# A change to a kernel

A Trainium2 kernel in Tile. Each change is traced through the code before it is run; then its result is given, and at the end why.

## The inputs

From the reference program:

~~~python
kernel_name = 'mk_gps_d1_gnn_r16_cd2c35'
~~~

The reference program's inputs, by name, type and shape:

~~~text
x: float32 [625, 1024]
src: int32 [20000]
dst: int32 [20000]
L0_gnn_W_self0: float32 [1024, 1024]
L0_gnn_W_neigh0: float32 [1024, 1024]
L0_gnn_b0: float32 [1024]
L0_gnn_W_self1: float32 [1024, 1024]
L0_gnn_W_neigh1: float32 [1024, 1024]
L0_gnn_b1: float32 [1024]
L0_mix_Wq: float32 [1024, 1024]
L0_mix_Wk: float32 [1024, 1024]
L0_mix_Wv: float32 [1024, 1024]
L0_mix_Wo: float32 [1024, 1024]
L0_mix_bo: float32 [1024]
L0_ffn_router_w: float32 [1024, 8]
L0_ffn_w1: float32 [8, 1024, 1024]
L0_ffn_w2: float32 [8, 1024, 1024]
L0_ffn_shared_gate_up: float32 [1024, 2048]
L0_ffn_shared_down: float32 [1024, 1024]
L0_ffn_shared_gate_w: float32 [1024, 1]
~~~

## The kernel

This version passes the check below. Lines that stand in the diff are not repeated here, as marked.

~~~python
from contextlib import ExitStack
import concourse.bass as bass
import concourse.tile as tile
from concourse import mybir
from concourse.bass import ds
from concourse._compat import with_exitstack
from concourse.masks import make_identity
F32 = mybir.dt.float32
F32R = mybir.dt.float32r
F16 = mybir.dt.float16
BF16 = mybir.dt.bfloat16
I32 = mybir.dt.int32
U32 = mybir.dt.uint32
AF = mybir.ActivationFunctionType
ALU = mybir.AluOpType
AX = mybir.AxisListType
N = 625
T = 125
NT = N // T
NP = N + 1
D = 1024
KT = D // 128
E = 20000
EC = E // T
GC = 32
HW = 313
NE = 8
CAP = 256
OVB = 6
ROWS = NE * CAP + OVB * 128
PARTS = ((0, 314), (314, 312))
EPS = 1e-5
MAGIC = 1.5 * 2.0 ** 23
@with_exitstack
def gps_layer(ctx: ExitStack, tc: tile.TileContext, x, src, dst,
              ws0, wn0, b0, ws1, wn1, b1, wq, wk, wv, wo, bo,
              router_w, w1, w2, sgu, sdown, sgw, out):
    nc = tc.nc
    const = ctx.enter_context(tc.tile_pool(name="const", bufs=1))
    big = ctx.enter_context(tc.tile_pool(name="big", bufs=6))
    wts = ctx.enter_context(tc.tile_pool(name="wts", bufs=3))
    tmp = ctx.enter_context(tc.tile_pool(name="tmp", bufs=3))
    small = ctx.enter_context(tc.tile_pool(name="small", bufs=4))
    psum = ctx.enter_context(tc.tile_pool(name="psum", bufs=8, space=bass.MemoryType.PSUM))
    dram = ctx.enter_context(tc.tile_pool(name="dram", bufs=1, space=bass.MemoryType.DRAM))
    def slot_t(name, dt=F32R):
        t = big.tile([128, KT, NP], dt, name=name, tag="big")
        return t
    def slot_n(name, dt=F32):
        t = big.tile([128, NT, D], dt, name=name, tag="big")
        return t
    def bank(name="ps"):
        return psum.tile([128, 512], F32, name=name, tag="ps")
    def split(srcap, hi, lo):
# ... lines 55 to 61 stand in the diff
        def add(self, ap):
            self.todo.append(ap)
# ... lines 64 to 78 stand in the diff
            lo = wts.tile([128, D], F32R, name="wlo", tag="wlo")
            split(r, hi, lo)
            b = ap.shape[2]
            return (hi.rearrange("p (a b) -> p a b", b=b), lo.rearrange("p (a b) -> p a b", b=b))
    st = Stream(3)
    def cols_ap(w, o):
# ... lines 85 to 90 stand in the diff
    def add_ts(w):
        for half in range(2):
# ... lines 93 to 100 stand in the diff
    add_ts(wn1)
    add_ts(ws1)
    for o in range(KT):
# ... lines 104 to 114 stand in the diff
                c = slice(t * T, (t + 1) * T)
                for k in range(2):
                    kt = 2 * u + k
                    f = first and kt == 0
                    s = last and kt == KT - 1
# ... lines 120 to 127 stand in the diff
                s = last and kt == KT - 1
# ... lines 129 to 134 stand in the diff
    nc.gpsimd.iota(iota, pattern=[[1, N]], base=0, channel_multiplier=0,
                   allow_small_or_imprecise_dtypes=True)
    ones = const.tile([128, 128], F32, name="ones")
    nc.vector.memset(ones, 1.0)
    eps = const.tile([128, 1], F32, name="eps")
    nc.vector.memset(eps, EPS)
    mid = const.tile([128, 1], F32, name="mid")
    nc.vector.memset(mid, -2000.0 / 4096.0)
    edges = const.tile([128, 2, EC], I32, name="edges")
    nc.sync.dma_start(edges[:T, 0, :], src.rearrange("(p c) -> p c", c=EC))
# ... lines 145 to 156 stand in the diff
            nc.vector.bn_stats(stt[:T, h, :], xt[:, h * 512:(h + 1) * 512])
        mv = small.tile([128, 2], F32, name="mv")
        nc.vector.bn_aggr(mv[:T], stt[:T])
        a = small.tile([128, 1], F32, name="lna")
        nc.vector.tensor_scalar(a[:T], mv[:T, 1:2], EPS, None, op0=ALU.add)
        y = small.tile([128, 1], F32, name="lny")
        nc.scalar.activation(y[:T], a[:T], AF.Sqrt)
        nc.vector.reciprocal(y[:T], y[:T])
        z = small.tile([128, 1], F32, name="lnz")
        nc.vector.scalar_tensor_tensor(z[:T], y[:T], y[:T, 0:1], a[:T], op0=ALU.mult, op1=ALU.mult)
        nc.vector.tensor_scalar(z[:T], z[:T], -0.5, 1.5, op0=ALU.mult, op1=ALU.add)
        nc.vector.tensor_mul(y[:T], y[:T], z[:T])
        nc.vector.tensor_scalar(yt, xt, mv[:T, 0:1], y[:T, 0:1], op0=ALU.subtract, op1=ALU.mult)
    def to_t(nat, t, hi, lo):
        for g in range(2):
            ps = bank("pst").rearrange("p (a b) -> p a b", b=128)
            for k in range(4):
                kt = 4 * g + k
                nc.tensor.transpose(ps[:, k, :T], nat[:, kt * 128:(kt + 1) * 128], ident[:T, :T])
            split(ps[:, :, :T], hi[:, 4 * g:4 * g + 4, t * T:(t + 1) * T],
                  lo[:, 4 * g:4 * g + 4, t * T:(t + 1) * T])
    def pad(*tiles):
        for t in tiles:
            nc.vector.memset(t[:, :, N:NP].bitcast(F32), 0.0)
    def recip(dsttile, a, scratch):
        nc.vector.reciprocal(dsttile, a)
        nc.vector.scalar_tensor_tensor(scratch, dsttile, -1.0, a, op0=ALU.mult, op1=ALU.mult)
        nc.vector.tensor_scalar(scratch, scratch, 2.0, None, op0=ALU.add)
        nc.vector.tensor_mul(dsttile, dsttile, scratch)
    xnh, xnl = slot_t("xnh"), slot_t("xnl")
    pad(xnh, xnl)
    for t in range(NT):
        xt = tmp.tile([128, D], F32, name="xt", tag="tmp")
        nc.sync.dma_start(xt[:T], x[t * T:(t + 1) * T, :])
        layernorm(xt[:T], xt[:T])
        to_t(xt[:T], t, xnh, xnl)
    at_ctx = ExitStack()
    atp = at_ctx.enter_context(tc.tile_pool(name="atp", bufs=1))
    ath = atp.tile([128, NT, NP], F32R, name="ath")
    atl = atp.tile([128, NT, NP], F32R, name="atl")
# ... lines 197 to 265 stand in the diff
    nc.gpsimd.memset(cbd, 0.0)
    for o in range(KT):
        ps = bank("psc")
        for t in range(NT):
            c = slice(o * 128, (o + 1) * 128)
            nc.tensor.matmul(ps[:, :128], knat[:T, t, c], vnat[:T, t, c], start=t == 0, stop=t == NT - 1)
# ... lines 272 to 296 stand in the diff
            n = min(n, N - c0)
            ps = bank("psa")
            nc.tensor.matmul(ps[:, :n], cbd[:, o, :], qt[:, o, c0:c0 + n], start=True, stop=True)
            split(ps[:, :n], aoh[:, o, c0:c0 + n], aol[:, o, c0:c0 + n])
    bsum = const.tile([128, D], F32, name="bsum", tag="shared")
    btmp = tmp.tile([128, D], F32, name="btmp", tag="tmp")
    nc.gpsimd.dma_start(bsum[:T], b1[None, :].to_broadcast([T, D]))
    nc.gpsimd.dma_start(btmp[:T], bo[None, :].to_broadcast([T, D]))
    nc.gpsimd.tensor_add(bsum[:T], bsum[:T], btmp[:T])
    accd = dram.tile([N, D], F32, name="accd")
    for half in range(2):
        hs = slice(half * 512, (half + 1) * 512)
        accs = [bank("pso") for _ in range(NT)]
        ts_half(aoh, aol, accs)
        for t in range(NT):
            xr = tmp.tile([128, 512], F32, name="xr", tag="tmp")
            nc.gpsimd.dma_start(xr[:T], x[t * T:(t + 1) * T, hs])
            nc.gpsimd.tensor_add(xr[:T], xr[:T], bsum[:T, hs])
            nc.vector.tensor_add(xr[:T], accs[t][:T, :], xr[:T])
            nc.gpsimd.dma_start(accd[t * T:(t + 1) * T, hs], xr[:T])
    xsd = dram.tile([ROWS, D], F32, name="xsd")
    ysd = dram.tile([ROWS, D], F32, name="ysd")
    zt = const.tile([128, 256], F32, name="zt")
    nc.gpsimd.memset(zt, 0.0)
    zrows = [(xsd, r) for r in range(0, ROWS, 256)] + [(ysd, r) for r in range(NE * CAP, ROWS, 256)]
    for buf, r in zrows:
        nc.gpsimd.dma_start(buf[r:r + 256, :].rearrange("(p a) (c d) -> p (a c) d", p=128, d=256),
                            zt[:, None, :].to_broadcast([128, 8, 256]))
    b0n = const.tile([KT, 128], F32, name="b0n")
    nc.gpsimd.dma_start(b0n, b0.rearrange("(k p) -> k p", p=128))
    b0t = const.tile([128, KT], F32, name="b0t")
    psb = bank("psb")
    nc.tensor.transpose(psb[:, :KT], b0n, ident[:KT, :KT])
    nc.vector.tensor_copy(b0t, psb[:, :KT])
    def neighbours(xh, xl, gh, gl):
        for half in range(2):
            hs = slice(half * 512, (half + 1) * 512)
            accs = [bank("psg") for _ in range(NT)]
            ts_half(xh, xl, accs)
            for t in range(NT):
                split(accs[t][:T, :], gh[:T, t, hs], gl[:T, t, hs])
    g0h, g0l = slot_n("g0h", F32R), slot_n("g0l", F32R)
    neighbours(xnh, xnl, g0h, g0l)
    hth, htl = slot_t("hth"), slot_t("htl")
    pad(hth, htl)
    for o in range(KT):
        accs = [bank("psh") for _ in PARTS]
        ws_tile(xnh, xnl, accs, PARTS, last=False)
        fo = slice(o * 128, (o + 1) * 128)
        for (c0, n), ps in zip(PARTS, accs):
            c = slice(c0, c0 + n)
            for s in range(NT):
                nc.tensor.matmul(ps[:, :n], g0h[:T, s, fo], ath[:T, s, c], start=False, stop=False)
                nc.tensor.matmul(ps[:, :n], g0h[:T, s, fo], atl[:T, s, c], start=False, stop=False)
                nc.tensor.matmul(ps[:, :n], g0l[:T, s, fo], ath[:T, s, c], start=False, stop=s == NT - 1)
            n = min(n, N - c0)
            c = slice(c0, c0 + n)
            hr = tmp.tile([128, 314], F32, name="hr", tag="tmp")
            nc.scalar.activation(hr[:, :n], ps[:, :n], AF.Relu, bias=b0t[:, o:o + 1])
            split(hr[:, :n], hth[:, o, c], htl[:, o, c])
    g1h, g1l = slot_n("g1h", F32R), slot_n("g1l", F32R)
    neighbours(hth, htl, g1h, g1l)
    x2 = slot_n("x2")
    for half in range(2):
        hs = slice(half * 512, (half + 1) * 512)
        accs = [bank("psx") for _ in range(NT)]
        ts_half(hth, htl, accs, last=False)
        for t in range(NT):
            c = slice(t * T, (t + 1) * T)
            ps = accs[t][:T, :]
            for s in range(NT):
                nc.tensor.matmul(ps, ath[:T, s, c], g1h[:T, s, hs], start=False, stop=False)
                nc.tensor.matmul(ps, atl[:T, s, c], g1h[:T, s, hs], start=False, stop=False)
                nc.tensor.matmul(ps, ath[:T, s, c], g1l[:T, s, hs], start=False, stop=s == NT - 1)
            nc.gpsimd.dma_start(x2[:T, t, hs], accd[c, hs])
            nc.vector.tensor_add(x2[:T, t, hs], ps, x2[:T, t, hs])
    at_ctx.close()
    xfh, xfl = slot_t("xfh"), slot_t("xfl")
    pad(xfh, xfl)
    late = ctx.enter_context(tc.tile_pool(name="late", bufs=1))
    rwf = late.tile([128, KT, 10], F32, name="rwf")
    nc.gpsimd.memset(rwf, 0.0)
    nc.gpsimd.dma_start(rwf[:, :, 0:NE], router_w.rearrange("(k p) e -> p k e", p=128))
    nc.gpsimd.dma_start(rwf[:, :, NE:NE + 1], sgw.rearrange("(k p) e -> p k e", p=128))
# ... lines 381 to 398 stand in the diff
    e256 = late.tile([128, NE], F32, name="e256")
    nc.vector.tensor_scalar(e256, it8, float(CAP), None, op0=ALU.mult)
    onesb = late.tile([128, 128], BF16, name="onesb")
    nc.vector.memset(onesb, 1.0)
    before = late.tile([128, 128], BF16, name="before")
    jp = late.tile([128, 128], F32, name="jp")
    nc.gpsimd.iota(jp, pattern=[[1, 128]], base=0, channel_multiplier=-1,
                   allow_small_or_imprecise_dtypes=True)
    nc.vector.tensor_scalar(before, jp, 0.0, None, op0=ALU.is_gt)
    def rt(name, *shape, dt=F32):
        return late.tile([128, *shape], dt, name=name)
    bc = lambda ap, n: ap[:, :, None].to_broadcast([T, NT, n])
    b8 = lambda ap: ap[:, None, :].to_broadcast([T, NT, NE])
    lg = rt("lg", NT, 10)
    nc.vector.tensor_copy(lg[:T], psr[:T])
    pm, pq, pscr = rt("pm", NT), rt("pq", NT), rt("pscr", NT)
    prob = rt("prob", NT, NE)
    nc.vector.reduce_max(pm[:T], lg[:T, :, :NE], axis=AX.X)
    nc.vector.tensor_tensor(prob[:T], lg[:T, :, :NE], bc(pm[:T], NE), op=ALU.subtract)
    nc.scalar.activation(prob[:T], prob[:T], AF.Exp)
    nc.vector.reduce_sum(pm[:T], prob[:T], axis=AX.X)
    recip(pq[:T], pm[:T], pscr[:T])
    nc.vector.tensor_tensor(prob[:T], prob[:T], bc(pq[:T], NE), op=ALU.mult)
    sg = rt("sg", NT)
    nc.scalar.activation(sg[:T], lg[:T, :, NE], AF.Sigmoid)
    top = rt("top", NT, 8)
    topi = rt("topi", NT, 8, dt=U32)
    for t in range(NT):
        nc.vector.max(top[:T, t, :], prob[:T, t, :])
        nc.vector.max_index(topi[:T, t, :], top[:T, t, :], prob[:T, t, :])
    tif = rt("tif", NT, 2)
    nc.vector.tensor_copy(tif[:T], topi[:T, :, 0:2])
    oh = [rt(f"oh{k}", NT, NE) for k in range(2)]
    for k in range(2):
        nc.vector.tensor_tensor(oh[k][:T], b8(it8[:T]), bc(tif[:T, :, k], NE), op=ALU.is_equal)
    hot = rt("hot", NT, NE, dt=BF16)
    nc.vector.tensor_add(hot[:T], oh[0][:T], oh[1][:T])
    psn = bank("psn").rearrange("p (t e) -> p t e", e=NE)
    for t in range(NT + 1):
        for s in range(min(t, NT)):
            nc.tensor.matmul(psn[:, t, :] if t == NT else psn[:T, t, :],
                             onesb[:T, :] if t == NT else onesb[:T, :T], hot[:T, s, :],
                             start=s == 0, stop=t == NT and s == NT - 1)
        if t < NT:
            nc.tensor.matmul(psn[:T, t, :], before[:T, :T], hot[:T, t, :], start=t == 0, stop=True)
    rk = rt("rk", NT + 1, NE)
    nc.vector.tensor_copy(rk[:T], psn[:T, :NT + 1, :])
    cnt = rk[:T, NT, :]
    ovn, ovt = rt("ovn", NE), rt("ovt", NE)
    nc.vector.tensor_scalar(ovn[:T], cnt, float(CAP), None, op0=ALU.is_gt)
    for m in range(1, 3):
        nc.vector.scalar_tensor_tensor(ovn[:T], cnt, float(CAP + 128 * m), ovn[:T], op0=ALU.is_gt, op1=ALU.add)
    ovb = rt("ovb", NE + 1)
    nc.vector.memset(ovb, 0.0)
    for e in range(NE):
        nc.vector.tensor_add(ovb[:T, e + 1:e + 2], ovb[:T, e:e + 1], ovn[:T, e:e + 1])
    nc.vector.tensor_scalar(ovt[:T], ovb[:T, :NE], 128.0, float(NE * CAP - CAP), op0=ALU.mult, op1=ALU.add)
    nc.vector.tensor_sub(ovt[:T], ovt[:T], e256[:T])
    sm, sl = rt("sm", NT, NE), rt("sl", NT, NE)
    nc.vector.tensor_scalar(sm[:T], rk[:T, :NT, :], float(CAP), None, op0=ALU.is_ge)
    nc.vector.tensor_tensor(sm[:T], sm[:T], b8(ovt[:T]), op=ALU.mult)
    nc.vector.tensor_add(sm[:T], sm[:T], rk[:T, :NT, :])
    nc.vector.tensor_tensor(sm[:T], sm[:T], b8(e256[:T]), op=ALU.add)
    slot = [rt(f"slot{k}", NT, dt=I32) for k in range(2)]
    slf = rt("slf", NT)
    for k in range(2):
        nc.vector.tensor_mul(sl[:T], sm[:T], oh[k][:T])
        nc.vector.reduce_sum(slf[:T], sl[:T], axis=AX.X)
        nc.vector.tensor_copy(slot[k][:T], slf[:T])
    oe, oi = rt("oe", OVB), rt("oi", OVB + 1, dt=I32)
    for j in range(OVB):
        nc.vector.tensor_scalar(ovn[:1], ovb[:1, 1:], float(j), None, op0=ALU.is_le)
        nc.vector.reduce_sum(oe[:1, j:j + 1], ovn[:1], axis=AX.X)
    nc.vector.tensor_scalar(oi[:1, :OVB], oe[:1], float(NE - 1), None, op0=ALU.min)
    nc.vector.tensor_copy(oi[:1, OVB:], ovb[:1, NE:])
    for t in range(NT):
# ... lines 475 to 518 stand in the diff
            for u in range(4):
                wh, wl = nxt()
                for b in range(blocks):
                    c = slice(b * 128, (b + 1) * 128)
                    for k in range(2):
                        kt = 2 * u + k
                        nc.tensor.matmul(accs[b], he[:, 0, kt, c], wh[:, k, :], start=kt == 0, stop=False)
                        nc.tensor.matmul(accs[b], he[:, 0, kt, c], wl[:, k, :], start=False, stop=False)
                        nc.tensor.matmul(accs[b], he[:, 1, kt, c], wh[:, k, :], start=False, stop=kt == KT - 1)
            for b in range(blocks):
# ... lines 529 to 554 stand in the diff
            nc.gpsimd.indirect_dma_start(
                out=ys[k][:T, t, :], out_offset=None, in_=ysd[:, :],
                in_offset=bass.IndirectOffsetOnAxis(ap=slot[k][:T, t:t + 1], axis=0))
    for half in range(2):
        hs = slice(half * 512, (half + 1) * 512)
        accs = [bank("psz") for _ in range(NT)]
        ts_half(sth, stl, accs)
        for t in range(NT):
            o = x2[:T, t, hs]
            for k in range(2):
                nc.vector.scalar_tensor_tensor(o, ys[k][:T, t, hs], top[:T, t, k:k + 1], o, op0=ALU.mult, op1=ALU.add)
            nc.vector.scalar_tensor_tensor(o, accs[t][:T, :], sg[:T, t:t + 1], o, op0=ALU.mult, op1=ALU.add)
            nc.sync.dma_start(out[t * T:(t + 1) * T, hs], o)
_INS = ['x', 'src', 'dst', 'L0_gnn_W_self0', 'L0_gnn_W_neigh0', 'L0_gnn_b0', 'L0_gnn_W_self1',
        'L0_gnn_W_neigh1', 'L0_gnn_b1', 'L0_mix_Wq', 'L0_mix_Wk', 'L0_mix_Wv', 'L0_mix_Wo', 'L0_mix_bo',
        'L0_ffn_router_w', 'L0_ffn_w1', 'L0_ffn_w2', 'L0_ffn_shared_gate_up', 'L0_ffn_shared_down',
        'L0_ffn_shared_gate_w']
_OUTS = [((N, D), 'float32')]
def kernel(**inputs):
    import numpy as _np
    import concourse.bacc as _bacc
    import concourse.tile as _tile
    from concourse import mybir as _mybir
    from concourse.bass_utils import run_bass_kernel_spmd as _run
    nc = _bacc.Bacc("TRN2", target_bir_lowering=False, num_devices=1)
    arrays, args = {}, []
    for name in _INS:
        a = _np.ascontiguousarray(inputs[name])
        arrays[f"in_{name}_dram"] = a
        args.append(nc.dram_tensor(f"in_{name}_dram", a.shape, _mybir.dt.from_np(a.dtype), kind="ExternalInput").ap())
    for i, (shape, dtype) in enumerate(_OUTS):
        dt = _mybir.dt.from_np(_np.dtype(dtype))
        args.append(nc.dram_tensor(f"out_{i}_dram", shape, dt, kind="ExternalOutput").ap())
    with _tile.TileContext(nc) as tc:
        gps_layer(tc, *args)
    r = _run(nc, [arrays], core_ids=[0])
    got = tuple(r.results[0][f"out_{i}_dram"] for i in range(len(_OUTS)))
    return got[0]
~~~

## The check

Each version is built for the chip and then run in the instruction-level simulator with its race detector on. The run must end, and the outputs must be finite and agree with the reference within bounds. A version can fail by a data race, a semaphore race, a deadlock, NaN or inf, wrong values, a read of memory that it has not written, or a refusal by the build. The simulator fills memory that was never written with NaN and refuses most reads of bytes that still belong to an earlier tile. Tile gives a tile its slot at its first write; tiles of one tag take their slots in the order in which the code first writes them, while other ready work may be reordered; a deadlock over slots is found when the kernel is built.

## Change 1, to the kernel above

~~~diff
--- before.py
+++ after.py
@@ -55,7 +55,8 @@
         nc.scalar.copy(hi, srcap)
         nc.vector.tensor_sub(lo, srcap, hi.bitcast(F32))
     class Stream:
-        def __init__(self, ahead):
+        def __init__(self, ahead, pool=wts, tag="wraw"):
+            self.pool, self.tag, self.ready = pool, tag, []
             self.todo, self.loaded, self.ahead, self.raw = [], 0, ahead, {}
             self.used = 0
             self.stop = None
@@ -64,15 +65,17 @@
         def load(self, upto):
             while self.loaded < min(upto, len(self.todo), self.stop or upto):
                 ap = self.todo[self.loaded]
-                r = wts.tile([128, D], F32, name="wraw", tag="wraw")
+                r = self.pool.tile([128, D], F32, name="wraw", tag=self.tag)
                 v = r.rearrange("p (a b) -> p a b", b=ap.shape[2])
                 nc.sync.dma_start(v, ap)
                 self.raw[self.loaded] = r
                 self.loaded += 1
         def next(self):
+            if self.ready:
+                return self.ready.pop(0)
             i = self.used
             self.used += 1
-            self.load(i + self.ahead)
+            self.load(max(i + self.ahead, i + 1))
             ap = self.todo[i]
             r = self.raw.pop(i)
             hi = wts.tile([128, D], F32R, name="whi", tag="whi")
@@ -85,6 +88,9 @@
         return w.rearrange("(k p) n -> p k n", p=128)[:, :, o * 128:(o + 1) * 128]
     def rows_ap(w, half, u):
         return w.rearrange("(k p) n -> p k n", p=128)[:, 2 * u:2 * u + 2, half * 512:(half + 1) * 512]
+    def pair_aps(w):
+        v = w.rearrange("(k p) n -> p k n", p=128)
+        return [v[:, 4 * g:4 * g + 4, q * 256:(q + 1) * 256] for q in range(4) for g in range(2)]
     def add_ws(w, base=0):
         for o in range(KT):
             st.add(cols_ap(w, base + o))
@@ -93,8 +99,8 @@
             for u in range(4):
                 st.add(rows_ap(w, half, u))
     add_ws(wk)
+    add_ts(wq)
     add_ts(wv)
-    add_ts(wq)
     add_ts(wo)
     add_ts(wn0)
     add_ws(ws0)
@@ -104,11 +110,12 @@
         st.add(cols_ap(sgu, o))
         st.add(cols_ap(sgu, KT + o))
     for e in range(NE):
-        add_ws(w1[e])
+        for a in pair_aps(w1[e]):
+            st.add(a)
         add_ts(w2[e])
     st.stop = len(st.todo)
     add_ts(sdown)
-    def ts_half(xh, xl, accs, first=True, last=True):
+    def ts_half(xh, xl, accs, first=True, last=True, step=None):
         for u in range(4):
             wh, wl = st.next()
             for t in range(NT):
@@ -120,8 +127,10 @@
                     nc.tensor.matmul(accs[t][:T, :], xh[:, kt, c], wh[:, k, :], start=f, stop=False)
                     nc.tensor.matmul(accs[t][:T, :], xh[:, kt, c], wl[:, k, :], start=False, stop=False)
                     nc.tensor.matmul(accs[t][:T, :], xl[:, kt, c], wh[:, k, :], start=False, stop=s)
-    def ws_tile(xh, xl, accs, parts, last=True):
-        wh, wl = st.next()
+            if step:
+                step(u)
+    def ws_tile(xh, xl, accs, parts, last=True, w=None, step=None):
+        wh, wl = w or st.next()
         for kt in range(KT):
             for (c0, n), ps in zip(parts, accs):
                 c = slice(c0, c0 + n)
@@ -129,6 +138,8 @@
                 nc.tensor.matmul(ps[:, :n], wh[:, kt, :], xh[:, kt, c], start=kt == 0, stop=False)
                 nc.tensor.matmul(ps[:, :n], wh[:, kt, :], xl[:, kt, c], start=False, stop=False)
                 nc.tensor.matmul(ps[:, :n], wl[:, kt, :], xh[:, kt, c], start=False, stop=s)
+            if step:
+                step()
     ident = const.tile([128, 128], F32, name="ident")
     make_identity(nc, ident)
     iota = const.tile([128, N], F16, name="iota")
@@ -145,12 +156,12 @@
     nc.sync.dma_start(edges[:T, 1, :], dst.rearrange("(p c) -> p c", c=EC))
     srcf = const.tile([128, EC], F32, name="srcf")
     dstf = const.tile([128, EC], F32, name="dstf")
-    dval = const.tile([128, EC], F32, name="dval")
+    sval = const.tile([128, EC], F32, name="sval")
     nc.vector.tensor_copy(srcf[:T], edges[:T, 0, :])
     nc.vector.tensor_copy(dstf[:T], edges[:T, 1, :])
-    nc.vector.tensor_scalar(dval[:T], dstf[:T], float(HW), None, op0=ALU.is_ge)
-    nc.vector.scalar_tensor_tensor(dstf[:T], dval[:T], -float(HW), dstf[:T], op0=ALU.mult, op1=ALU.add)
-    nc.vector.tensor_scalar(dval[:T], dval[:T], 4095.0, 1.0, op0=ALU.mult, op1=ALU.add)
+    nc.vector.tensor_scalar(sval[:T], srcf[:T], float(HW), None, op0=ALU.is_ge)
+    nc.vector.scalar_tensor_tensor(srcf[:T], sval[:T], -float(HW), srcf[:T], op0=ALU.mult, op1=ALU.add)
+    nc.vector.tensor_scalar(sval[:T], sval[:T], 4095.0, 1.0, op0=ALU.mult, op1=ALU.add)
     def layernorm(xt, yt):
         stt = small.tile([128, 2, 6], F32, name="bnst")
         for h in range(2):
@@ -197,69 +208,118 @@
     araw = slot_n("araw")
     NH = 10
     hotb = big.tile([128, NH, N + HW], F16, name="hotb", tag="big")
-    for g in range(EC // GC):
-        pa = [bank("pa") for _ in range(NT)]
-        for c in range(GC):
-            e = g * GC + c
-            ohs, ohd = hotb[:, e % NH, :N], hotb[:, e % NH, N:]
-            nc.vector.tensor_scalar(ohs[:T], iota[:T], srcf[:T, e:e + 1], None, op0=ALU.is_equal)
-            nc.vector.tensor_scalar(ohd[:T], iota[:T, :HW], dstf[:T, e:e + 1], dval[:T, e:e + 1],
-                                    op0=ALU.is_equal, op1=ALU.mult)
-            for s in range(NT):
-                nc.tensor.matmul(pa[s][:T, :HW], ohs[:T, s * T:(s + 1) * T], ohd[:T],
-                                 start=c == 0, stop=c == GC - 1)
-        for s in range(NT):
-            ct = tmp.tile([128, 2, HW], F32, name="ct", tag="tmp")
-            c1, c0 = ct[:T, 0, :], ct[:T, 1, :]
-            nc.scalar.activation(c1, pa[s][:T, :HW], AF.Identity, bias=mid[:T], scale=2.0 ** -12)
-            nc.gpsimd.tensor_scalar(c1, c1, MAGIC, MAGIC, op0=ALU.add, op1=ALU.subtract)
-            a0, a1 = araw[:T, s, :HW], araw[:T, s, HW:NP]
-            if g == 0:
-                nc.vector.scalar_tensor_tensor(a0, c1, -4096.0, pa[s][:T, :HW], op0=ALU.mult, op1=ALU.add)
-                nc.gpsimd.tensor_copy(a1, c1)
-            else:
-                nc.vector.scalar_tensor_tensor(c0, c1, -4096.0, pa[s][:T, :HW], op0=ALU.mult, op1=ALU.add)
-                nc.gpsimd.tensor_add(a0, a0, c0)
-                nc.gpsimd.tensor_add(a1, a1, c1)
-    dinv = tmp.tile([128, NP], F32, name="dinv", tag="tmp")
-    for c0, n in PARTS:
-        ps = bank("psd")
-        for s in range(NT):
-            nc.tensor.matmul(ps[:, :n], ones[:T, :], araw[:T, s, c0:c0 + n], start=s == 0, stop=s == NT - 1)
-        dg = tmp.tile([128, 2, 314], F32, name="dg", tag="tmp")
-        nc.vector.tensor_scalar(dg[:, 0, :n], ps[:, :n], 1.0, None, op0=ALU.max)
-        recip(dinv[:, c0:c0 + n], dg[:, 0, :n], dg[:, 1, :n])
-    for s in range(NT):
-        nc.vector.tensor_mul(araw[:T, s, :NP], araw[:T, s, :NP], dinv[:T])
-        split(araw[:T, s, :NP], ath[:T, s, :], atl[:T, s, :])
+    def count_edges():
+        for g in range(EC // GC):
+            pa = [bank("pa") for _ in range(NT)]
+            for c in range(GC):
+                e = g * GC + c
+                ohd, ohs = hotb[:, e % NH, :N], hotb[:, e % NH, N:]
+                nc.vector.tensor_scalar(ohd[:T], iota[:T], dstf[:T, e:e + 1], None, op0=ALU.is_equal)
+                nc.vector.tensor_scalar(ohs[:T], iota[:T, :HW], srcf[:T, e:e + 1], sval[:T, e:e + 1],
+                                        op0=ALU.is_equal, op1=ALU.mult)
+                for j in range(NT):
+                    nc.tensor.matmul(pa[j][:T, :HW], ohd[:T, j * T:(j + 1) * T], ohs[:T],
+                                     start=c == 0, stop=c == GC - 1)
+                if c < GC - 1:
+                    yield
+            for j in range(NT):
+                ct = tmp.tile([128, 2, HW], F32, name="ct", tag="tmp")
+                c1, c0 = ct[:T, 0, :], ct[:T, 1, :]
+                nc.scalar.activation(c1, pa[j][:T, :HW], AF.Identity, bias=mid[:T], scale=2.0 ** -12)
+                nc.gpsimd.tensor_scalar(c1, c1, MAGIC, MAGIC, op0=ALU.add, op1=ALU.subtract)
+                a0, a1 = araw[:T, j, :HW], araw[:T, j, HW:NP]
+                if g == 0:
+                    nc.vector.scalar_tensor_tensor(a0, c1, -4096.0, pa[j][:T, :HW], op0=ALU.mult, op1=ALU.add)
+                    nc.gpsimd.tensor_copy(a1, c1)
+                else:
+                    nc.vector.scalar_tensor_tensor(c0, c1, -4096.0, pa[j][:T, :HW], op0=ALU.mult, op1=ALU.add)
+                    nc.gpsimd.tensor_add(a0, a0, c0)
+                    nc.gpsimd.tensor_add(a1, a1, c1)
+            yield
+    edge_steps = count_edges()
+    todo = [0.0]
+    def edge_step():
+        todo[0] += EC / 64.0
+        while todo[0] >= 1.0:
+            todo[0] -= 1.0
+            next(edge_steps, None)
     knat = slot_n("knat")
     ksum = const.tile([128, KT], F32, name="ksum")
     krs = const.tile([128, KT], F32, name="krs")
     kscr = const.tile([128, KT], F32, name="kscr")
+    def keys_back(o, ke):
+        for t0, n in ((0, 3), (3, 2)):
+            ps = bank("pskt").rearrange("p (a b) -> p a b", b=128)
+            for t in range(n):
+                nc.tensor.transpose(ps[:T, t, :], ke[:, (t0 + t) * T:(t0 + t + 1) * T], ident)
+            nc.scalar.copy(knat[:T, t0:t0 + n, o * 128:(o + 1) * 128], ps[:T, :n, :])
+    kes = {}
+    kqb = big.tile([128, 8, 640], F32, name="kqb", tag="big")
     for o in range(KT):
         accs = [bank("psk") for _ in PARTS]
-        ws_tile(xnh, xnl, accs, PARTS)
+        ws_tile(xnh, xnl, accs, PARTS, step=edge_step)
         mx = small.tile([128, 4], F32, name="mx")
         for i, (c0, n) in enumerate(PARTS):
             nc.vector.reduce_max(mx[:, i:i + 1], accs[i][:, :min(n, N - c0)], axis=AX.X)
         nc.vector.tensor_scalar(mx[:, 2:3], mx[:, 0:1], mx[:, 1:2], -1.0, op0=ALU.max, op1=ALU.mult)
-        ke = tmp.tile([128, N], F32, name="ke", tag="tmp")
+        kes[o] = ke = kqb[:, o % 3, :N]
         for i, (c0, n) in enumerate(PARTS):
             n = min(n, N - c0)
             nc.scalar.activation(ke[:, c0:c0 + n], accs[i][:, :n], AF.Exp, bias=mx[:, 2:3],
                                  accum_out=mx[:, i:i + 1])
         nc.vector.tensor_add(ksum[:, o:o + 1], mx[:, 0:1], mx[:, 1:2])
-        for t0, n in ((0, 3), (3, 2)):
-            ps = bank("pskt").rearrange("p (a b) -> p a b", b=128)
-            for t in range(n):
-                nc.tensor.transpose(ps[:T, t, :], ke[:, (t0 + t) * T:(t0 + t + 1) * T], ident)
-            nc.vector.tensor_copy(knat[:T, t0:t0 + n, o * 128:(o + 1) * 128], ps[:T, :n, :])
+        if o:
+            keys_back(o - 1, kes[o - 1])
+    for _ in edge_steps:
+        pass
+    def adjacency():
+        for j in range(NT):
+            dg = small.tile([128, 4], F32, name="dg")
+            nc.vector.reduce_sum(dg[:T, 0:1], araw[:T, j, :N], axis=AX.X)
+            nc.vector.tensor_scalar(dg[:T, 1:2], dg[:T, 0:1], 1.0, None, op0=ALU.max)
+            recip(dg[:T, 2:3], dg[:T, 1:2], dg[:T, 3:4])
+            nc.vector.tensor_scalar(araw[:T, j, :N], araw[:T, j, :N], dg[:T, 2:3], None, op0=ALU.mult)
+            for s0, n in ((0, 3), (3, 2)):
+                ps = bank("psat").rearrange("p (a b) -> p a b", b=128)
+                for s in range(n):
+                    nc.tensor.transpose(ps[:T, s, :T], araw[:T, j, (s0 + s) * T:(s0 + s + 1) * T], ident[:T, :T])
+                c = slice(j * T, (j + 1) * T)
+                split(ps[:T, :n, :T], ath[:T, s0:s0 + n, c], atl[:T, s0:s0 + n, c])
+        for a in (ath, atl):
+            nc.vector.memset(a[:T, :, N:NP].bitcast(F32), 0.0)
+    qt = slot_t("qt", F32)
+    def queries_back(half, t, q):
+        qf = q.rearrange("p h d -> p (h d)")
+        pt = bank("psqt").rearrange("p (a b) -> p a b", b=128)
+        for k in range(4):
+            nc.tensor.transpose(pt[:, k, :T], qf[:T, k * 128:(k + 1) * 128], ident[:T, :T])
+        nc.scalar.copy(qt[:, 4 * half:4 * half + 4, t * T:(t + 1) * T], pt[:, :, :T])
+    def queries(half, accs):
+        for t in range(NT):
+            ps = accs[t][:T, :].rearrange("p (h d) -> p h d", d=64)
+            q = kqb[:, 3 + t, :512].rearrange("p (h d) -> p h d", d=64)
+            qm = small.tile([128, 3, 8], F32, name="qm")
+            nc.vector.reduce_max(qm[:T, 0, :], ps, axis=AX.X)
+            nc.vector.tensor_tensor(q[:T], ps, qm[:T, 0, :, None].to_broadcast([T, 8, 64]), op=ALU.subtract)
+            nc.scalar.activation(q[:T], q[:T], AF.Exp)
+            nc.vector.reduce_sum(qm[:T, 0, :], q[:T], axis=AX.X)
+            recip(qm[:T, 1, :], qm[:T, 0, :], qm[:T, 2, :])
+            nc.vector.tensor_tensor(q[:T], q[:T], qm[:T, 1, :, None].to_broadcast([T, 8, 64]), op=ALU.mult)
+            yield half, t, q
+    accs = [bank("psq") for _ in range(NT)]
+    ts_half(xnh, xnl, accs, step=lambda u: keys_back(KT - 1, kes[KT - 1]) if u == 0 else None)
+    back = queries(0, accs)
+    accs = [bank("psq") for _ in range(NT)]
+    ts_half(xnh, xnl, accs, step=lambda u: [queries_back(*a) for a in (next(back, None), next(back, None)) if a])
+    back = queries(1, accs)
+    adjacency()
     vnat = slot_n("vnat")
     for half in range(2):
         accs = [bank("psv") for _ in range(NT)]
-        ts_half(xnh, xnl, accs)
+        ts_half(xnh, xnl, accs, step=lambda u: [queries_back(*a) for a in (next(back, None), next(back, None)) if a])
         for t in range(NT):
-            nc.scalar.copy(vnat[:T, t, half * 512:(half + 1) * 512], accs[t][:T, :])
+            (nc.scalar.copy if t % 2 else nc.vector.tensor_copy)(
+                vnat[:T, t, half * 512:(half + 1) * 512], accs[t][:T, :])
     recip(krs, ksum, kscr)
     nc.vector.tensor_scalar(krs, krs, 0.125, None, op0=ALU.mult)
     cbd = const.tile([128, KT, 128], F32, name="cbd", tag="shared")
@@ -272,25 +332,6 @@
         for h in range(2):
             r = slice(h * 64, (h + 1) * 64)
             nc.vector.tensor_scalar(cbd[r, o, r], ps[r, r], krs[r, o:o + 1], None, op0=ALU.mult)
-    qt = slot_t("qt", F32)
-    for half in range(2):
-        accs = [bank("psq") for _ in range(NT)]
-        ts_half(xnh, xnl, accs)
-        for t in range(NT):
-            ps = accs[t][:T, :].rearrange("p (h d) -> p h d", d=64)
-            q = tmp.tile([128, 8, 64], F32, name="q", tag="tmp")
-            qm = small.tile([128, 3, 8], F32, name="qm")
-            nc.vector.reduce_max(qm[:T, 0, :], ps, axis=AX.X)
-            nc.vector.tensor_tensor(q[:T], ps, qm[:T, 0, :, None].to_broadcast([T, 8, 64]), op=ALU.subtract)
-            nc.scalar.activation(q[:T], q[:T], AF.Exp)
-            nc.vector.reduce_sum(qm[:T, 0, :], q[:T], axis=AX.X)
-            recip(qm[:T, 1, :], qm[:T, 0, :], qm[:T, 2, :])
-            nc.vector.tensor_tensor(q[:T], q[:T], qm[:T, 1, :, None].to_broadcast([T, 8, 64]), op=ALU.mult)
-            qf = q.rearrange("p h d -> p (h d)")
-            pt = bank("psqt").rearrange("p (a b) -> p a b", b=128)
-            for k in range(4):
-                nc.tensor.transpose(pt[:, k, :T], qf[:T, k * 128:(k + 1) * 128], ident[:T, :T])
-            nc.scalar.copy(qt[:, 4 * half:4 * half + 4, t * T:(t + 1) * T], pt[:, :, :T])
     aoh, aol = slot_t("aoh"), slot_t("aol")
     for o in range(KT):
         for c0, n in PARTS:
@@ -381,18 +422,37 @@
     rwh = late.tile([128, KT, 10], F32R, name="rwh")
     rwl = late.tile([128, KT, 10], F32R, name="rwl")
     split(rwf, rwh, rwl)
-    xf = []
+    xfn = slot_n("xfn")
+    sth = stl = None
     psr = bank("psr").rearrange("p (t e) -> p t e", t=NT + 3)[:, :NT, :10]
-    for t in range(NT):
-        xft = late.tile([128, D], F32, name=f"xf{t}")
-        xf.append(xft)
-        layernorm(x2[:T, t, :], xft[:T])
-        to_t(xft[:T], t, xfh, xfl)
+    def logits(t):
         c = slice(t * T, (t + 1) * T)
         for kt in range(KT):
             nc.tensor.matmul(psr[:T, t, :], xfh[:, kt, c], rwh[:, kt, :], start=kt == 0, stop=False)
             nc.tensor.matmul(psr[:T, t, :], xfh[:, kt, c], rwl[:, kt, :], start=False, stop=False)
             nc.tensor.matmul(psr[:T, t, :], xfl[:, kt, c], rwh[:, kt, :], start=False, stop=kt == KT - 1)
+    SPARTS = ((0, 3 * T - 1), (3 * T - 1, NP - 3 * T + 1))
+    def shared_mul(o, g, u):
+        for i, (c0, n) in enumerate(SPARTS):
+            n = min(n, N - c0)
+            sx = tmp.tile([128, 3 * T], F32, name="sgt", tag="tmp")
+            nc.scalar.activation(sx[:, :n], g[i][:, :n], AF.Silu)
+            nc.vector.tensor_mul(sx[:, :n], sx[:, :n], u[i][:, :n])
+            split(sx[:, :n], sth[:, o, c0:c0 + n], stl[:, o, c0:c0 + n])
+    for t in range(NT):
+        layernorm(x2[:T, t, :], xfn[:T, t, :])
+        to_t(xfn[:T, t, :], t, xfh, xfl)
+        if t == 2:
+            wg, wu = st.next(), st.next()
+            ga, up = [bank("psga")], [bank("psup")]
+            ws_tile(xfh, xfl, ga, SPARTS[:1], w=wg)
+            ws_tile(xfh, xfl, up, SPARTS[:1], w=wu)
+    ga.append(bank("psga"))
+    up.append(bank("psup"))
+    ws_tile(xfh, xfl, ga[1:], SPARTS[1:], w=wg)
+    ws_tile(xfh, xfl, up[1:], SPARTS[1:], w=wu)
+    for t in range(NT):
+        logits(t)
     it8 = late.tile([128, NE], F32, name="it8")
     nc.gpsimd.iota(it8, pattern=[[1, NE]], base=0, channel_multiplier=0,
                    allow_small_or_imprecise_dtypes=True)
@@ -475,44 +535,48 @@
         for k in range(2):
             nc.gpsimd.indirect_dma_start(
                 out=xsd[:, :], out_offset=bass.IndirectOffsetOnAxis(ap=slot[k][:T, t:t + 1], axis=0),
-                in_=xf[t][:T, :], in_offset=None)
+                in_=xfn[:T, t, :], in_offset=None)
     sth, stl = slot_t("sth"), slot_t("stl")
-    for o in range(KT):
-        ga = [bank("psga") for _ in PARTS]
-        ws_tile(xfh, xfl, ga, PARTS)
-        up = [bank("psup") for _ in PARTS]
-        ws_tile(xfh, xfl, up, PARTS)
-        for i, (c0, n) in enumerate(PARTS):
-            n = min(n, N - c0)
-            s = tmp.tile([128, 314], F32, name="sgt", tag="tmp")
-            nc.scalar.activation(s[:, :n], ga[i][:, :n], AF.Silu)
-            nc.vector.tensor_mul(s[:, :n], s[:, :n], up[i][:, :n])
-            split(s[:, :n], sth[:, o, c0:c0 + n], stl[:, o, c0:c0 + n])
-    def expert_in(row, blocks):
+    shared_mul(0, ga, up)
+    for o in range(1, KT):
+        ga = [bank("psga") for _ in SPARTS]
+        ws_tile(xfh, xfl, ga, SPARTS)
+        up = [bank("psup") for _ in SPARTS]
+        ws_tile(xfh, xfl, up, SPARTS)
+        shared_mul(o, ga, up)
+    def expert_load(row, blocks):
+        xb = late.tile([128, 2, D], F32, name="xb")
+        for b in range(blocks):
+            nc.gpsimd.dma_start(xb[:, b, :], xsd[ds(row + b * 128, 128), :])
+        return xb
+    def expert_in(xb, blocks):
         xs = big.tile([128, 2, KT, 128 * blocks], F32R, name="xs", tag="big")
         for b in range(blocks):
-            xb = tmp.tile([128, D], F32, name="xb", tag="tmp")
-            nc.gpsimd.dma_start(xb, xsd[ds(row + b * 128, 128), :])
             for g in range(2):
                 ps = bank("psxt").rearrange("p (a b) -> p a b", b=128)
                 for k in range(4):
-                    nc.tensor.transpose(ps[:, k, :], xb[:, (4 * g + k) * 128:(4 * g + k + 1) * 128], ident)
+                    nc.tensor.transpose(ps[:, k, :], xb[:, b, (4 * g + k) * 128:(4 * g + k + 1) * 128], ident)
                 split(ps, xs[:, 0, 4 * g:4 * g + 4, b * 128:(b + 1) * 128],
                       xs[:, 1, 4 * g:4 * g + 4, b * 128:(b + 1) * 128])
         return xs
-    def expert(row, blocks, xs, nxt):
+    def expert(row, blocks, xs, nxt, between=None):
         w = 128 * blocks
         he = big.tile([128, 2, KT, w], F32R, name="he", tag="big")
-        for o in range(KT):
-            ps = bank("pse")
-            wh, wl = nxt()
-            for kt in range(KT):
-                nc.tensor.matmul(ps[:, :w], wh[:, kt, :], xs[:, 0, kt, :], start=kt == 0, stop=False)
-                nc.tensor.matmul(ps[:, :w], wh[:, kt, :], xs[:, 1, kt, :], start=False, stop=False)
-                nc.tensor.matmul(ps[:, :w], wl[:, kt, :], xs[:, 0, kt, :], start=False, stop=kt == KT - 1)
-            s = tmp.tile([128, w], F32, name="set", tag="tmp")
-            nc.scalar.activation(s, ps[:, :w], AF.Silu)
-            split(s, he[:, 0, o, :], he[:, 1, o, :])
+        for q in range(KT // 2):
+            ps = bank("pse").rearrange("p (a b) -> p a b", a=2)
+            for g in range(2):
+                wh, wl = nxt()
+                for a in range(2):
+                    for k in range(4):
+                        kt = 4 * g + k
+                        c = slice(a * 128, (a + 1) * 128)
+                        nc.tensor.matmul(ps[:, a, :w], wh[:, k, c], xs[:, 0, kt, :], start=kt == 0, stop=False)
+                        nc.tensor.matmul(ps[:, a, :w], wh[:, k, c], xs[:, 1, kt, :], start=False, stop=False)
+                        nc.tensor.matmul(ps[:, a, :w], wl[:, k, c], xs[:, 0, kt, :], start=False, stop=kt == KT - 1)
+            s = tmp.tile([128, 2, w], F32, name="set", tag="tmp")
+            nc.scalar.activation(s, ps[:, :, :w], AF.Silu)
+            split(s, he[:, 0, 2 * q:2 * q + 2, :], he[:, 1, 2 * q:2 * q + 2, :])
+        r = between() if between else None
         for half in range(2):
             hs = slice(half * 512, (half + 1) * 512)
             accs = [bank("psy") for _ in range(blocks)]
@@ -529,26 +593,26 @@
                 y = tmp.tile([128, 512], F32, name="y", tag="tmp")
                 nc.vector.tensor_copy(y, accs[b])
                 nc.gpsimd.dma_start(ysd[ds(row + b * 128, 128), hs], y)
+        return r
+    xs = expert_in(expert_load(0, 2), 2)
     for e in range(NE):
-        xs = expert_in(e * CAP, 2)
-        expert(e * CAP, 2, xs, st.next)
+        last = e == NE - 1
+        xb = None if last else expert_load((e + 1) * CAP, 2)
+        xs = expert(e * CAP, 2, xs, st.next, None if last else lambda: expert_in(xb, 2))
     st.stop = None
+    st.load(st.used + 3)
+    st.ready = [st.next(), st.next()]
     n_over = nc.values_load(oi[0:1, OVB:OVB + 1], min_val=0, max_val=OVB)
     with tc.For_i(0, n_over, 1) as j:
         ej = nc.values_load(oi[0:1, ds(j, 1)], min_val=0, max_val=NE - 1)
         row = NE * CAP + j * 128
-        xs = expert_in(row, 1)
-        aps = []
-        for o in range(KT):
-            aps.append(w1[ds(ej, 1)].rearrange("e (k p) n -> p (e k) n", p=128)[:, :, o * 128:(o + 1) * 128])
+        ov = Stream(1, tag="tmp", pool=tmp)
+        for a in pair_aps(w1[ds(ej, 1)].rearrange("e k n -> (e k) n")):
+            ov.add(a)
         for half in range(2):
             for u in range(4):
-                aps.append(w2[ds(ej, 1)].rearrange("e (k p) n -> p (e k) n", p=128)
-                           [:, 2 * u:2 * u + 2, half * 512:(half + 1) * 512])
-        keep = (st.todo, st.loaded, st.used, st.raw)
-        st.todo, st.loaded, st.used, st.raw = aps, 0, 0, {}
-        expert(row, 1, xs, st.next)
-        st.todo, st.loaded, st.used, st.raw = keep
+                ov.add(rows_ap(w2[ds(ej, 1)].rearrange("e k n -> (e k) n"), half, u))
+        expert(row, 1, expert_in(expert_load(row, 1), 1), ov.next)
     ys = [slot_n(f"ys{k}") for k in range(2)]
     for t in range(NT):
         for k in range(2):
~~~

### Trace

1. Hunks in order, without judgement.
 - `Stream`: new `pool`, `tag`, `ready`; `next` pops `ready` first.
 - `pair_aps`: `[128, 4, 256]` blocks of `w1`. The todo list now has `wq` before `wv`.
 - `ts_half` and `ws_tile` gain `step` and `w`.
 - Edges: `dval` becomes `sval`; the source is split at 313.
 - `count_edges` is a generator run inside the key loop; `adjacency` transposes `araw` into `ath`/`atl`.
 - `kqb` (tag `big`) holds keys and queries; query post-processing is delayed into later `ts_half` calls; `qt` moves up.
 - `xfn` (tag `big`) replaces five `late` tiles; the first shared tile runs early in `SPARTS`; `logits` moves later.
 - `expert_load`, `expert_in`, `expert`: `xb` in `late`; `pse` is split into two halves of one bank.
 - Overflow loop: `ov` stream with raws in `tmp`; two shared weights preloaded.

2. Stream counts. `pair_aps` yields 4 x 2 = 8 blocks, and `expert` calls `nxt()` 4 x 2 = 8 times, then 8 for `w2`: 16 per expert, as queued. With `ahead=3` the raws outstanding are i, i+1, i+2 in three `wraw` slots. Queue order wk, wq, wv matches use order.

3. Edge generator. Each group of 32 yields 31 + 1 = 32 times, five groups 160. `todo[0] += EC / 64.0` adds 2.5 on each of 8 x 8 = 64 steps, so 160 `next` calls are made, and `for _ in edge_steps` drains the end. `ohs` carries 1 or 4096, exact in fp16. `araw[:T, j, HW:NP]` is sources 313..624 plus column 625, which no shifted source (at most 311) reaches. Degree is now a row sum over `:N` per destination, the same quantity as the former column sum. `adjacency` writes `ath[:T, s0:s0+n, c]` for all five s and j, and memsets column 625, so every column read through `PARTS` is written.

4. PSUM slots in the key loop: five `pa`, two `psk` and one `pskt` make eight. Each tile's readers precede the next first write needing its slot, so this closes.

5. Is there a slot cycle at the queries? Five old `psq` are unread in code order when the second half first writes five new ones; 10 exceeds 8. New banks 3 and 4 need old banks 0 and 1 released. Their readers are `reduce_max` and the subtract, on VectorE, into `kqb[:, 3 + t]` and `qm`; neither depends on the new banks. That work is ready and may be scheduled ahead, so the wait can be met. The first `psqt` needs old bank 2 read, also independent. At `psv` the subtract of half 1 into `kqb[:, 3]` must follow half 0's transposes, whose `psqt` tiles were first written before any `psv`. No cycle is found, though this relies on that reordering.

6. The `next(back, None)` pairs: u=0 takes t 0 and 1, u=1 takes 2 and 3, u=2 takes 4 and None, so all five come out. `queries(0, accs)` binds the old list before `accs` is reassigned. `keys_back(KT - 1, ...)` runs at u=0 of the first query half, before `knat` is used for `cbd`.

7. `big` has six slots. `xnh, xnl, hotb, araw, kqb, knat` fill them; `qt` takes `hotb`'s after the drain; `vnat` takes `araw`'s after `adjacency`. Later `x2, xfh, xfl, xfn, sth, stl` are six; `xs` follows the release of `xfn`/`xfh`. In the expert loop `x2, sth, stl, xs, he` and the next `xs` are six, and the next `he` takes the old `xs` or `he` slot. This closes.

8. SBUF in bytes while `atp` is open. const: 512+1280+512+32+32+1280+1920+96+4096+1024+512+32 = 11328. `big` 6 x 20480 = 122880; `wts` 9 x 4096 = 36864; `tmp` 12288; `atp` 25088; `small` about 1408 including the new `dg` (128). Total about 209856, below the limit of about 208 KiB. `late` later drops 20480 and gains 8192 for `xb`.

9. Early shared tile. `SPARTS[0]` is columns 0..373, written by t = 0, 1, 2 (0..374). Held banks: two `psga`, two `psup`, then `psr` and, after it is read, `psn`: at most five of eight. `wg`, `wu` hold two of three `whi`. `sth` is None only until `slot_t` assigns it before `shared_mul(0, ga, up)`. This closes.

10. Expert bank. `ps = bank("pse").rearrange("p (a b) -> p a b", a=2)` gives [128, 2, 256] fp32: both halves lie in one 2 KiB bank. The loops are g outside, a inside, with `start=kt == 0`. First expert, q=0, w=256:
 - g=0, a=0: kt 0..3; `start=True` at kt=0; a partial sum P0 over four blocks sits in columns 0..255, bits set.
 - g=0, a=1: kt=0 with `start=True` on columns 256..511.
 - g=1, a=0: kt=4, `start=False`, meant to add to P0.
 - g=1, a=1: kt=4..7, `start=False`.

11. Does the second `start=True` harm a=0? The Trainium skill's PSUM page says that a first matmul clears the written bits over the whole bank on the quadrants it writes, whichever bytes it writes, and that two groups open at once there cannot both use it. The output has 128 partitions, so all four quadrants are cleared. Columns 0..255 keep data P0 but lose their bits. At g=1, a=0, kt=4 the matmul meets clear bits and overwrites P0. The end value of a=0 is the sum over kt 4..7 only. Columns 256..511 keep their bits from their own start, so a=1 is complete.

12. Could an order on TensorE avoid it? The page says matmuls start and complete in program order, and both halves write one tile in that order, so the overwrite occurs on every trip: q = 0..3, e = 0..7. In the overflow loop w=128 places the halves at columns 0 and 256, again one bank. The passing expert code had one group per bank. In `psr` and `psn`, each group is finished before the next start clears the bits, so they are not affected.

13. Consequence: `nc.scalar.activation(s, ps[:, :, :w], AF.Silu)` reads finite values, half of the hidden blocks (even o) missing half the contraction. `he` is wrong, so `ysd`, `ys` and the output are wrong, weighted by `top`, far beyond rounding. No error is raised on the chip for this.

14. Overflow loop briefly: `ready` holds two of three `whi`/`wlo`; `ov` rotates through the third and takes its raws from `tmp`. After the loop two `ready` pairs plus six `next` calls make the eight `sdown` loads. No fault found.

15. Forecast: the cleared bits in `pse` are certain on every schedule and give finite wrong sums. The slot reuse of step 5 is the only earlier doubt, and it was answered by independent VectorE readers. Wrong values are expected.

Verdict before the run: it gives wrong values (chance of passing: 4 in 100).

### Result

The version deadlocked.

~~~text
DeadlockException: Deadlock detected!
Tile wraw_10985 (needed by I-10986, InstDMACopy from kernel.py::70) is waiting for a slot of tag 'wraw' (without tag= or offset=, a tile's tag is its name) of pool 'wts' (bufs=3); all of that tag's slots are held by wraw_10418, wraw_10424, wraw_10949.
Tile whi_10491 (needed by I-10444, BassTileLoopBlock from kernel.py::606) is waiting for a slot of tag 'whi' (without tag= or offset=, a tile's tag is its name) of pool 'wts' (bufs=3); only 2 of that tag's slots are held (by whi_10420, whi_10426), but this control-flow block can't start until as many are free as its body uses.
If the tiles on a line above must be live at the same time, raise bufs= for their tag or give some of them another tag.
  line 652, in kernel: with _tile.TileContext(nc) as tc:
~~~

## Trying a fix

The second line is the root: the loop block I-10444 needs more free `whi` slots than the one left, while whi_10420 and whi_10426 hold two of three. Those are the two pairs of `st.ready = [st.next(), st.next()]`, read only after the loop. Its body calls `ov.next` sixteen times, so rotation through one slot is not granted. The first line follows: wraw_10418, wraw_10424 and wraw_10949 wait for splits after the loop. The repair here is to free `whi` and `wlo` before the loop. Dropping the `ready` line does so and keeps `st.load(st.used + 3)`, whose raws the body never needs. Separately, step 11's overwrite in `pse` stands: both weight pairs are fetched first, then half 0 finishes before half 1 starts, keeping one bank and one activation.

~~~diff
--- before.py
+++ after.py
@@ -565,7 +565,8 @@
         for q in range(KT // 2):
             ps = bank("pse").rearrange("p (a b) -> p a b", a=2)
-            for g in range(2):
-                wh, wl = nxt()
-                for a in range(2):
+            pair = [nxt(), nxt()]
+            for a in range(2):
+                for g in range(2):
+                    wh, wl = pair[g]
                     for k in range(4):
                         kt = 4 * g + k
@@ -602,5 +603,4 @@
     st.stop = None
     st.load(st.used + 3)
-    st.ready = [st.next(), st.next()]
     n_over = nc.values_load(oi[0:1, OVB:OVB + 1], min_val=0, max_val=OVB)
     with tc.For_i(0, n_over, 1) as j:
~~~

With no split weight live over the loop, all three `whi` and `wlo` slots are free; the three preloaded raws sit in a tag that the body leaves alone. The reordered halves clear only bits of finished sums. Two weight pairs are now live at once, within three slots, and the overflow stream's two raws release after their splits. SBUF and PSUM totals stay. A pass is likely; a further hidden numeric or race fault is the remaining risk. Chance of passing: 84 in 100.

The patched version passed the check.

The run confirms that the two edits together build and give right values; neither was tested alone, and the patched version was not run on a chip. The patch cures both faults. It gives up the two weight pairs split before the loop, so `self.ready` stays empty, and in `pse` it holds the first pair until half 1 has read it. The printed code shows no other place to mend.

## Why change 1 failed

The rule that decides comes from the message: a control-flow block cannot start until as many slots are free as its body uses. Tiles whose readers stand only after `tc.For_i(0, n_over, 1)`, in the last `ts_half(sth, stl, accs)`, cannot free theirs for it. In the kernel before change 1, `st.stop` kept shared-down loads back and no `ready` list existed, so the loop met free `whi` and `wlo` slots.

The second fault has its own rule, from the PSUM page of the Trainium skill: a first matmul clears the written bits of its whole bank on the quadrants that it writes, and leaves the data. A sum still open there is then overwritten; a finished one keeps its value. Before change 1 each `pse` bank held one group.

On a chip. The build stops while the instructions are being ordered, so no program exists and nothing reaches a chip.

The trace in hindsight. Step 14 went wrong: "`ready` holds two of three `whi`/`wlo`; `ov` rotates through the third". It had the right count, then treated the loop like straight code, where one slot can be reused from one `next` call to the following one. It assumed without a check that a loop block may start with fewer free slots than its body uses. Setting `st.ready`, consumed after the loop, beside `hi = wts.tile(...)` reached through `ov.next` shows slots held across a block that needs the same tag. Step 14 also left out that the second `st.next()` loads a fourth raw, leaving two unread `wraw` tiles across the loop.

Steps 10 to 13 found a separate fault in `pse`. That reasoning stands on the page, but no run showed its effect: the first build stopped before any value, and the patched version had the order of the halves already changed. Step 15 called the slot reuse of step 5 "the only earlier doubt", which was false: the loop of step 14 was another, and a slot deadlock at build precedes any value.

To carry over. When a change preloads tiles before a dynamic loop for use after it, count the slots those tiles hold of each tag the loop body also allocates: by the message, the block starts only when as many are free as its body uses, so one free slot to rotate through was not enough here.
